# A change to a kernel

A Trainium2 kernel in raw Bass. Each change is traced through the code before it is run; then its result is given, and at the end why.

## The inputs

The reference program's inputs, by name, type and shape:

~~~text
x: float32 [32, 128, 256]
ctx_1024: float32 [32, 128, 256]
condB_tau: float32 [32]
fside_BxS2_0: float32 [32, 128]
condB_pt: float32 [32]
_lenS2: int32 [32]
L0_xcond_Wq: float32 [256, 256]
L0_xcond_bq: float32 [256]
L0_xcond_Wk: float32 [256, 256]
L0_xcond_bk: float32 [256]
L0_xcond_Wv: float32 [256, 256]
L0_xcond_bv: float32 [256]
L0_xcond_Wo: float32 [256, 256]
L0_xcond_bo: float32 [256]
L0_ffn_gate: float32 [256, 8]
L0_ffn_W1: float32 [8, 256, 1024]
L0_ffn_b1: float32 [8, 1024]
L0_ffn_W2: float32 [8, 1024, 256]
L0_ffn_b2: float32 [8, 256]
L0_ffn_Ws1: float32 [256, 1024]
L0_ffn_bs1: float32 [1024]
L0_ffn_Ws2: float32 [1024, 256]
L0_ffn_bs2: float32 [256]
L1_xcond_Wq: float32 [256, 256]
L1_xcond_bq: float32 [256]
L1_xcond_Wk: float32 [256, 256]
L1_xcond_bk: float32 [256]
L1_xcond_Wv: float32 [256, 256]
L1_xcond_bv: float32 [256]
L1_xcond_Wo: float32 [256, 256]
L1_xcond_bo: float32 [256]
L1_ffn_w_gate: float32 [1024, 256]
L1_ffn_w_up: float32 [1024, 256]
L1_ffn_w_down: float32 [256, 1024]
L2_xcond_W_a: float32 [256, 256]
L2_xcond_W_c: float32 [256, 512]
L2_ffn_bn_gamma: float32 [256]
L2_ffn_bn_beta: float32 [256]
L2_ffn_w_q: float32 [2048, 256]
L2_ffn_keys_p: float32 [8, 64, 2, 128]
L2_ffn_down: float32 [16384, 256]
L2_ffn_up: float32 [16384, 256]
L3_xcond_Wq: float32 [256, 256]
L3_xcond_bq: float32 [256]
L3_xcond_Wk: float32 [256, 256]
L3_xcond_bk: float32 [256]
L3_xcond_Wv: float32 [256, 256]
L3_xcond_bv: float32 [256]
L3_xcond_Wo: float32 [256, 256]
L3_xcond_bo: float32 [256]
L3_ffn_gate_w: float32 [8, 256]
L3_ffn_expert_w: float32 [8, 256, 256]
~~~

## The kernel

This version passes the check below. Parts that the changes do not touch are left out, as marked.

~~~python
from contextlib import ExitStack
import concourse.bass as bass
from concourse import mybir
ALU = mybir.AluOpType
ACT = mybir.ActivationFunctionType
F32 = mybir.dt.float32
BF16 = mybir.dt.bfloat16
F16 = mybir.dt.float16
I32 = mybir.dt.int32
U32 = mybir.dt.uint32
AX_X = mybir.AxisListType.X
P = 128
TILES = 32
# ... lines 14 to 67 left out
    def wait_full(self, eng, turn, use):
        eng.wait_ge(self.full, turn * self.per + self.at[use] + 1)
# ... lines 70 to 94 left out
def attention(nc, keep, tag, w, ctxT, following, load_first=False, integers=None):
    with ExitStack() as ctx:
# ... lines 97 to 99 left out
            return keep["semaphore"](f"{tag}_{name}")
        def bank(name):
            return ctx.enter_context(nc.psum_tensor(f"{tag}_ps_{name}", [P, 512], F32))
        X, MV, ident, marks = keep["X"], keep["MV"], keep["ident"], keep["marks"]
        wq, wk, wv, wo, bq, bk, bv, bo = (w.at[n] for n in ("wq", "wk", "wv", "wo", "bq", "bk", "bv", "bo"))
        rstd = sb("rstd", [P, TILES])
        nmr = sb("nmr", [P, TILES])
# ... lines 107 to 117 left out
        xn = sb("xn", [P, G, D])
# ... lines 119 to 142 left out
        xn_ready, xt_full, xt_taken = sem("xn_ready"), sem("xt_full"), sem("xt_taken")
# ... lines 144 to 151 left out
        block = ctx.enter_context(nc.Block())
        @block.sync
        def _(sp):
            def load(g):
                s = g % 2
                sp.dma_start(ctx_t[:, s, :, :], ctx_v[:, :, g * GT:(g + 1) * GT]).then_inc(ctx_loaded[s], 16)
                sp.dma_start(tau[:, s, :], keep["tau"][:, g * GT:(g + 1) * GT]).then_inc(ctx_loaded[s], 16)
                sp.dma_start(delta[:, s, :], keep["delta"][:, g * GT:(g + 1) * GT]).then_inc(ctx_loaded[s], 16)
            load(0)
            if load_first:
                w.load(sp)
            load(1)
            following.load(sp)
            for g in range(2, GROUPS):
                sp.wait_ge(v_full, 2 * (g - 2) + 2)
                sp.wait_ge(k_ready, KC * (g - 2) + KC)
                sp.wait_ge(delta_ready, g - 1)
                load(g)
        @block.scalar
        def _(act):
# ... lines 172 to 177 left out
            def norm(g):
                for u in range(G):
                    t = g * G + u
                    ins = act.activation(xn[:, u:u + 1, :], X[:, t:t + 1, :], ACT.Identity,
                                         scale=rstd[:, t:t + 1], bias=nmr[:, t:t + 1])
                ins.then_inc(xn_ready, 1)
# ... lines 184 to 207 left out
            def group(g, s):
                more = not is_last(g)
# ... lines 210 to 240 left out
            act.activation(rstd[:, :], MV[:, :, 1], ACT.Sqrt, bias=keep["eps"][:, 0:1]).then_inc(rstd_sq, 1)
# ... lines 242 to 257 left out
        def _(pool):
# ... lines 259 to 278 left out
            def rows(t, parity):
# ... lines 280 to 282 left out
                pool.tensor_tensor(tmp[:, parity:parity + 1, :], x,
                                   bo2[:, :].rearrange("p (a n) -> p a n", a=1), ALU.add).then_inc(tmp_ready, 1)
                pool.wait_ge(tmp_ready, t + 1)
                pool.wait_ge(y_taken, t + 1)
                pool.tensor_tensor(x, y[:, parity, :].rearrange("p (a n) -> p a n", a=1),
                                   tmp[:, parity:parity + 1, :], ALU.add).then_inc(x_ready, 1)
            def group(g, s):
                more = not is_last(g)
# ... lines 291 to 308 left out
        def _(pe):
# ... lines 310 to 316 left out
            def columns(g, n, dst):
                pe.wait_ge(xn_ready, g + 1)
# ... lines 319 to 393 left out
            def group(g, s):
                more = not is_last(g)
# ... lines 396 to 470 left out
        def _(dve):
# ... lines 472 to 516 left out
            for k in range(KC):
                dve.tensor_scalar(bvw[:, k, :], ident[:, :], 0.0, bv[:, k:k + 1], ALU.mult, ALU.add).then_inc(bvw_ready, 1)
# ... lines 519 to 522 left out
            dve.reciprocal(rstd[:, :], rstd[:, :]).then_inc(rstd_ready, 1)
            dve.wait_ge(rstd_ready, 1)
            dve.scalar_tensor_tensor(nmr[:, :], MV[:, :, 0], -1.0, rstd[:, :], ALU.mult, ALU.mult).then_inc(norm_ready, 1)
            dve.wait_ge(bo_full, 1)
            dve.tensor_tensor(bo2[:, :], ps_m[:, 0:D], bo[:, :], ALU.add).then_inc(bo_taken, 1)
# ... lines 528 to 533 left out
ROUND = 12582912.0
TOTALS_AT = 4 * G + 1
ROUND_FROM = TOTALS_AT + 1
class BitWeights:
# ... lines 538 to 548 left out
        self.wmean = sb("wmean", [P, 4])
# ... lines 550 to 552 left out
            keep["semaphore"]("bq_consts"), keep["semaphore"]("bq_sums_ready"), keep["semaphore"]("bq_summed"))
        self.mean_link, self.scales_ready = keep["semaphore"]("bq_mean_link"), keep["semaphore"]("bq_scales_ready")
        self.shifted, self.whole, self.clipped = (
            keep["semaphore"]("bq_shifted"), keep["semaphore"]("bq_whole"), keep["semaphore"]("bq_clipped"))
    def constants(self, pool):
        pool.memset(self.ones[:, :], 1.0).then_inc(self.consts, 1)
        pool.memset(self.wmean[:, :], 0.0).then_inc(self.consts, 1)
        pool.memset(self.shift[:, 0:1], ROUND).then_inc(self.consts, 1)
        pool.memset(self.shift[:, 1:2], -ROUND).then_inc(self.consts, 1)
# ... lines 562 to 573 left out
    def scales(self, dve, src):
        dve.wait_ge(self.consts, 4)
        dve.wait_ge(self.summed, 1)
        dve.tensor_scalar(self.wmean[:, 0:3], src, 1.0 / (D * INNER), 1e-5, ALU.mult, ALU.max).then_inc(
            self.mean_link, 1)
        dve.wait_ge(self.mean_link, 1)
        dve.reciprocal(self.wscale[:, :], self.wmean[:, 0:3]).then_inc(self.scales_ready, 1)
# ... lines 581 to 605 left out
def layer_norm_scale(act, dve, keep, rstd, sq, done):
    if act is not None:
        act.activation(rstd[:, :], keep["MV"][:, :, 1], ACT.Sqrt, bias=keep["eps"][:, 0:1]).then_inc(sq, 1)
    if dve is not None:
        dve.wait_ge(sq, 1)
        dve.reciprocal(rstd[:, :], rstd[:, :]).then_inc(done, 1)
        dve.wait_ge(done, 1)
def shared_ffn(nc, keep, w, probs, idx, row_dram, sum_dram, load_held, following):
# ... lines 614 to 618 left out
    with ExitStack() as ctx:
# ... lines 620 to 622 left out
            return keep["semaphore"](f"{tag}_{name}")
        X, MV, ident = keep["X"], keep["MV"], keep["ident"]
        w1, w2, gate, b1, b2 = (w.at[n] for n in ("w1", "w2", "gate", "b1", "b2"))
        rstd = sb("rstd", [P, TILES])
# ... lines 627 to 635 left out
        before = sb("before", [P, P])
# ... lines 637 to 679 left out
        xn_ready, probs_ready, probs_stored = sem("xn_ready"), sem("probs_ready"), sem("probs_stored")
# ... lines 681 to 689 left out
        block = ctx.enter_context(nc.Block())
# ... lines 691 to 697 left out
        def _(sp):
            following.load(sp)
            for g in range(GROUPS):
                sp.wait_ge(xn_ready, (g + 1) * G)
                sp.dma_start(row_v[:, g * G:(g + 1) * G, 0:D], row[:, g % 2, :, :]).then_inc(row_stored[g % 2], 16)
            sp.wait_ge(probs_ready, 1)
            sp.dma_start(row_v[:, :, D:ROW], probs[:, :, :]).then_inc(probs_stored, 16)
            for g in range(GROUPS):
                sp.wait_ge(sum_ready, g + 1)
                sp.dma_start(sum_v[:, g * G:(g + 1) * G, :], new[:, :, :]).then_inc(sum_stored, 16)
                if g in (1, 2):
                    load_held(sp, g - 1)
            for s in range(2):
                sp.wait_ge(row_stored[s], 16 * (GROUPS // 2))
            sp.wait_ge(probs_stored, 16)
            sp.wait_ge(sum_stored, 16 * GROUPS)
        @block.gpsimd
        def _(pool):
            pool.memset(ones[:, :], 1.0).then_inc(pool_link, 1)
            pool.memset(carry[:, :], 1.0).then_inc(pool_link, 1)
            pool.wait_ge(pool_link, 2)
            pool.affine_select(out=before[:, :], in_=ones[:, :], compare_op=ALU.is_gt, fill=0.0, base=0,
                               pattern=[[1, P]], channel_multiplier=-1).then_inc(consts, 1)
            pool.memset(carry[:, :].rearrange("p (e t) -> p e t", e=EXPERTS)[:, :, 0:1], 0.0).then_inc(consts, 1)
            pool.iota(iota_i[:, :], [[1, P]], base=0, channel_multiplier=0).then_inc(pool_link, 1)
            pool.iota(part_i[:, :], [[0, 1]], base=0, channel_multiplier=1).then_inc(pool_link, 1)
            pool.iota(tile_i[:, :], [[0, EXPERTS], [1, TILES]], base=0, channel_multiplier=0).then_inc(pool_link, 1)
            pool.wait_ge(pool_link, 5)
            pool.tensor_copy(iota[:, :], iota_i[:, :]).then_inc(consts, 1)
            pool.tensor_copy(iota_b[:, :], iota_i[:, :]).then_inc(consts, 1)
            pool.tensor_copy(part[:, :], part_i[:, :]).then_inc(consts, 1)
            pool.tensor_copy(tile_f[:, :], tile_i[:, :]).then_inc(consts, 1)
        @block.scalar
        def _(act):
            layer_norm_scale(act, None, keep, rstd, rstd_sq, rstd_done)
            w.wait(act)
            def columns(g):
                for i in range(2):
                    first.wait_full(act, g, f"xt{i}")
                    at = g * GT + i * 256
                    first.take(act.activation(xnT[:, :, at:at + 256],
                                              first.bank(f"xt{i}")[:, :].rearrange("p (k n) -> p k n", k=KC),
                                              ACT.Copy), f"xt{i}")
            columns(0)
            for g in range(GROUPS):
                for c in range(HCH):
                    main.wait_full(act, g, f"up{c}")
                    main.take(act.activation(hT[:, c, :], main.bank(f"up{c}")[:, :], ACT.Gelu_apprx_tanh,
                                             bias=b1[:, c:c + 1]), f"up{c}")
                    if g == 0 and c < GROUPS - 1:
                        columns(c + 1)
                if g == 0:
                    act.wait_ge(lg_shifted, 1)
                    act.activation(lg[:, :, :], lg[:, :, :], ACT.Exp).then_inc(lg_exp, 1)
        @block.tensor
        def _(pe):
# ... lines 754 to 756 left out
            def columns(g):
                for i in range(2):
                    first.claim(pe, g, f"xt{i}")
                    for u in (2 * i, 2 * i + 1):
                        pe.wait_ge(xn_ready, g * G + u + 1)
# ... lines 762 to 830 left out
        def _(dve):
            layer_norm_scale(None, dve, keep, rstd, rstd_sq, rstd_done)
            w.wait(dve)
            def norm(g):
                if g >= 2:
                    dve.wait_ge(row_stored[g % 2], g // 2 * 16)
                    first.wait_full(dve, g - 2, "xt1")
                for u in range(G):
                    t = g * G + u
                    dve.tensor_scalar(row[:, g % 2, u, :], X[:, t, :], MV[:, t, 0:1], rstd[:, t:t + 1], ALU.subtract,
                                      ALU.mult).then_inc(xn_ready, 1)
            def gate_softmax():
# ... lines 843 to 847 left out
                dve.tensor_tensor(lg[:, :, :], ps_lg, lmx[:, :].rearrange("p (t a) -> p t a", a=1).broadcast_to(each),
                                  ALU.subtract).then_inc(lg_shifted, 1)
                dve.wait_ge(lg_exp, 1)
                link.inc(dve.tensor_reduce(lsum[:, :], lg[:, :, :], AX_X, ALU.add))
# ... lines 852 to 854 left out
                dve.tensor_tensor(probs[:, :, :], lg[:, :, :],
                                  lsum[:, :].rearrange("p (t a) -> p t a", a=1).broadcast_to(each),
                                  ALU.mult).then_inc(probs_ready, 1)
                link.close()
            def add_rows(g, u):
# ... lines 860 to 863 left out
                main.take(dve.tensor_tensor(tmp[:, u, :], main.bank(f"y{u}")[:, 0:D], b2[:, :], ALU.add), f"y{u}")
                main.wait_taken(dve, g, f"y{u}")
                dve.tensor_tensor(new[:, u, :], X[:, t, :], tmp[:, u, :], ALU.add).then_inc(sum_link, 1)
# ... lines 867 to 869 left out
            def wide(v):
                return v.rearrange("p (e a) -> p e a", a=1).broadcast_to([P, EXPERTS, TILES])
# ... lines 872 to 887 left out
            def try_bits(b):
                link = links[b]
                link.inc(dve.tensor_tensor(cand[:, :, :], bits[:, :, :], thr[:, :].rearrange(
                    "p (a e) -> p a e", a=1).broadcast_to([P, 3, EXPERTS]), ALU.bitwise_or))
                link.wait(dve)
                link.inc(dve.tensor_tensor(
                    flags[:, :, :, :], pe_t[:, :, :].rearrange("p (a e) t -> p a e t", a=1).broadcast_to(three),
                    cand[:, :, :].bitcast(F32).rearrange("p n (e a) -> p n e a", a=1).broadcast_to(three), ALU.is_ge))
                link.wait(dve)
                dve.tensor_reduce(counts[:, :, :], flags[:, :, :, :], AX_X, ALU.add).then_inc(part_ready, 1)
            def settle_bits(b):
# ... lines 899 to 902 left out
                link.inc(dve.tensor_reduce(reached[:, :], hit[:, :, :].rearrange("p n e -> p e n"), AX_X, ALU.add))
# ... lines 904 to 911 left out
            def flag_tokens():
# ... lines 913 to 915 left out
                dve.tensor_reduce(count[:, :], flag[:, :, :], AX_X, ALU.add).then_inc(part_ready, 1)
            def rank(n):
                dve.wait_ge(summed, n)
                step(dve.tensor_copy(tot[:, :], ps_b))
                step(dve.tensor_tensor_scan(inc_s[:, :], carry[:, :], tot[:, :], 0.0, ALU.mult, ALU.add))
                step(dve.tensor_tensor(inc_s[:, :], inc_s[:, :], tot[:, :], ALU.subtract))
                step(dve.tensor_tensor(pos[:, :], ps_a, inc_s[:, :], ALU.add))
            def choose():
                dve.wait_ge(counted, ROUNDS + 1)
                step(dve.tensor_scalar(need[:, :], ps_c[:, 0, :], -1.0, float(CAPACITY), ALU.mult, ALU.add))
# ... lines 926 to 929 left out
                step(dve.tensor_tensor(chosen[:, :], pos[:, :], flag[:, :, :].rearrange("p e t -> p (e t)"), ALU.add))
                dve.sem_inc(flags_ready, 1)
            def places():
# ... lines 933 to 939 left out
                step(dve.tensor_tensor(oh[:, :, :], hi[:, :].rearrange("p (n a) -> p n a", a=1).broadcast_to(four),
                                       iota[:, 0:SLOTS].rearrange("p (a c) -> p a c", a=1).broadcast_to(four),
                                       ALU.is_equal))
                step(dve.tensor_tensor(oh[:, :, :], oh[:, :, :],
                                       chosen[:, :].rearrange("p (n a) -> p n a", a=1).broadcast_to(four), ALU.mult))
                step(dve.tensor_scalar(rhs[:, :, 0:SLOTS], oh[:, :, :], part[:, 0:1], None, ALU.mult))
                step(dve.tensor_tensor(rhs[:, :, SLOTS:2 * SLOTS], oh[:, :, :],
                                       tile_f[:, :].rearrange("p (n a) -> p n a", a=1).broadcast_to(four), ALU.mult))
            def spread(n):
# ... lines 949 to 952 left out
                dve.tensor_tensor(lohot[:, n % 2, :, :],
                                  iota_b[:, :].rearrange("p (a c) -> p a c", a=1).broadcast_to(each),
                                  lo[:, at:at + PIECE].rearrange("p (t a) -> p t a", a=1).broadcast_to(each),
                                  ALU.is_equal).then_inc(lohot_ready, 1)
            def slot(g, k):
# ... lines 958 to 970 left out
                if PIECES - 1 in pieces_at(g, k):
                    dve.wait_ge(placed, PIECES)
                    step(dve.tensor_copy(half[:, :, :], ps_i[:, :, 0:SLOTS]))
                    step(dve.scalar_tensor_tensor(idx[:, :, :], ps_i[:, :, SLOTS:2 * SLOTS], float(P), half[:, :, :],
                                                  ALU.mult, ALU.add))
            for g in range(GROUPS):
                norm(g)
# ... lines 978 to 998 left out
def routed_ffn(nc, keep, w, held, idx, row_dram, sum_dram):
    tag = "ro"
    with ExitStack() as ctx:
# ... lines 1002 to 1004 left out
            return keep["semaphore"](f"{tag}_{name}")
        X, MV, ident = keep["X"], keep["MV"], keep["ident"]
# ... lines 1007 to 1027 left out
        block = ctx.enter_context(nc.Block())
        @block.sync
        def _(sp):
            for i in range(1, EXPERTS // 2):
                for s in range(2):
                    sp.wait_ge(y_ready, (i - 1) * 2 + s + 2)
                    load_expert(sp, w, held, s, i * 2 + s)
            sp.wait_ge(scattered, 16 * SLOTS * EXPERTS)
            for q in range(4):
                part = slice(q * TILES // 4, (q + 1) * TILES // 4)
                sp.dma_start(X[:, part, :], sum_v[:, part, :]).then_inc(x_loaded[q], 16)
        @block.gpsimd
        def _(pool):
# ... lines 1041 to 1048 left out
            def turn(i, last):
                for s in range(2):
# ... lines 1051 to 1054 left out
                    for c in range(SLOTS):
                        pool.indirect_dma_start(out=sum_dram[:, :], in_=y[:, s, c, :], in_offset=None,
                                                out_offset=bass.IndirectOffsetOnAxis(ap=tok[:, s, c:c + 1], axis=0),
                                                compute_op=ALU.add).then_inc(scattered, 16)
# ... lines 1059 to 1063 left out
        def _(act):
            def columns(e):
                for n in range(2):
                    first.wait_full(act, e, f"xt{n}")
                    first.take(act.activation(xnT[:, :, n * 256:(n + 1) * 256],
                                              first.bank(f"xt{n}")[:, :].rearrange("p (k n) -> p k n", k=KC),
                                              ACT.Copy), f"xt{n}")
            def turn(i, last):
                for s in range(2):
                    e = i * 2 + s
                    act.wait_ge(w_loaded[s], i * 64 + 64)
                    for c in range(HCH):
                        main.wait_full(act, e, f"up{c}")
                        main.take(act.activation(hT[:, c, :], main.bank(f"up{c}")[:, :], ACT.Gelu_apprx_tanh,
                                                 bias=b1[:, s, c:c + 1]), f"up{c}")
                    if not (last and s == 1):
                        columns(e + 1)
            columns(0)
            for i in range(0, EXPERTS // 2):
                turn(i, i == EXPERTS // 2 - 1)
# ... lines 1084 to 1123 left out
        def _(dve):
# ... lines 1125 to 1127 left out
            for i in range(0, EXPERTS // 2):
                for s in range(2):
# ... lines 1130 to 1136 left out
                    for u in range(SLOTS):
                        main.wait_full(dve, e, f"y{u}")
                        main.take(dve.tensor_tensor(tmp[:, u, :], main.bank(f"y{u}")[:, 0:D], b2[:, s, :], ALU.add),
# ... lines 1140 to 1145 left out
            for t in range(TILES):
                if t % (TILES // 4) == 0:
                    dve.wait_ge(x_loaded[t // (TILES // 4)], 16)
                ins = dve.bn_stats(bst[:, t, :], X[:, t, :])
# ... lines 1150 to 1153 left out
def bit_ffn(nc, keep, integers, following):
    tag = "bf"
    with ExitStack() as ctx:
# ... lines 1157 to 1159 left out
            return keep["semaphore"](f"{tag}_{name}")
        X, MV, ident = keep["X"], keep["MV"], keep["ident"]
        wmean = integers.wmean
# ... lines 1163 to 1166 left out
        rstd = sb("rstd", [P, TILES])
        nmr = sb("nmr", [P, TILES])
        xn = sb("xn", [P, 2, D])
        xqT = sb("xqT", [P, 2, KC, P], BF16)
        amx = sb("amx", [P, 2, 2])
        asc = sb("asc", [P, 2, 2])
        dq = sb("dq", [P, 2, 4])
# ... lines 1174 to 1180 left out
        xt = Ring(f"{tag}_xt", sem, banks[4:5], ["xt"])
# ... lines 1182 to 1184 left out
        nmr_ready = sem("nmr_ready")
        xn_ready, xr_ready, dq_ready = sem("xn_ready"), sem("xr_ready"), sem("dq_ready")
        asc_ready, hr_ready, h_link, row_link = sem("asc_ready"), sem("hr_ready"), sem("h_link"), sem("row_link")
        block = ctx.enter_context(nc.Block())
        @block.sync
        def _(sp):
            following.load(sp)
        @block.scalar
        def _(act):
            def norm(t):
                act.activation(xn[:, t % 2, :], X[:, t, :], ACT.Identity, scale=rstd[:, t:t + 1],
                               bias=nmr[:, t:t + 1]).then_inc(xn_ready, 1)
            def x_columns(t):
                xt.wait_full(act, t, "xt")
                xt.take(act.activation(xqT[:, t % 2, :, :], xt.bank("xt")[:, 0:D].rearrange("p (k n) -> p k n", k=KC),
                                       ACT.Identity, bias=shift[:, 1:2]), "xt")
            def gates(t):
                act.wait_ge(dq_ready, t + 1)
                for n in range(2):
                    gu.wait_full(act, t, f"g{n}")
                    gu.take(act.activation(gt[:, t % 2, n * 512:(n + 1) * 512], gu.bank(f"g{n}")[:, :], ACT.Silu,
                                           scale=dq[:, t % 2, 0:1]), f"g{n}")
            def h_rounded(t):
                act.wait_ge(asc_ready, t + 1)
                act.activation(hr[:, :], h[:, t % 2, :], ACT.Identity, scale=asc[:, t % 2, 1:2],
                               bias=shift[:, 0:1]).then_inc(hr_ready, 1)
            def h_columns(t):
                for n in range(2):
                    ht.wait_full(act, t, f"ht{n}")
                    ht.take(act.activation(hqT[:, 4 * n:4 * n + 4, :], ht.bank(f"ht{n}")[:, :].rearrange(
                        "p (k n) -> p k n", k=4), ACT.Identity, bias=shift[:, 1:2]), f"ht{n}")
            act.activation(rstd[:, :], MV[:, :, 1], ACT.Sqrt, bias=keep["eps"][:, 0:1]).then_inc(rstd_sq, 1)
            act.wait_ge(nmr_ready, 1)
            norm(0)
            norm(1)
# ... lines 1220 to 1235 stand in the diff
                r.start_empty(pe)
            def x_columns(t):
                xt.claim(pe, t, "xt")
                pe.wait_ge(xr_ready, t + 1)
                for k in range(KC):
                    ins = pe.transpose(xt.bank("xt")[:, k * P:(k + 1) * P], xn[:, t % 2, k * P:(k + 1) * P],
                                       ident[:, :])
                xt.filled(ins)
            def gates_and_ups(t):
                xt.wait_taken(pe, t, "xt")
                for a, wt in (("g", wg), ("u", wu)):
                    for n in range(2):
                        gu.claim(pe, t, f"{a}{n}")
                        for k in range(KC):
                            ins = pe.matmul(gu.bank(f"{a}{n}")[:, :], xqT[:, t % 2, k, :], wt[:, k, n * 512:(n + 1) * 512],
                                            start=(k == 0), stop=(k == KC - 1))
                        gu.filled(ins)
            def h_columns(t):
                pe.wait_ge(hr_ready, t + 1)
                for n in range(2):
                    ht.claim(pe, t, f"ht{n}")
                    for k in range(4):
                        at = (4 * n + k) * P
                        ins = pe.transpose(ht.bank(f"ht{n}")[:, k * P:(k + 1) * P], hr[:, at:at + P], ident[:, :])
                    ht.filled(ins)
# ... lines 1261 to 1273 left out
            for t in range(TILES):
                h_columns(t)
# ... lines 1276 to 1281 left out
        def _(dve):
# ... lines 1283 to 1287 left out
            def largest(src, s, a):
                return dve.tensor_reduce(amx[:, s, a:a + 1], src, AX_X, ALU.max, apply_absolute_value=True)
            def factors(s, at, inc):
                inc(dve.tensor_scalar(amx[:, s, at], amx[:, s, at], 1e-5, 1.0 / 127.0, ALU.max, ALU.mult))
                return dve.reciprocal(asc[:, s, at], amx[:, s, at])
            def x_rounded(t):
                dve.tensor_scalar(xn[:, t % 2, :], xn[:, t % 2, :], asc[:, t % 2, 0:1], ROUND, ALU.mult,
                                  ALU.add).then_inc(xr_ready, 1)
            def dequants(s):
                return dve.tensor_tensor(dq[:, s, :].rearrange("p (a b) -> p a b", a=2),
                                         wmean[:, :].rearrange("p (a b) -> p a b", a=2),
                                         amx[:, s, :].rearrange("p (a b) -> p a b", b=1).broadcast_to([P, 2, 2]), ALU.mult)
            dve.wait_ge(rstd_sq, 1)
            step(dve.reciprocal(rstd[:, :], rstd[:, :]))
            dve.scalar_tensor_tensor(nmr[:, :], MV[:, :, 0], -1.0, rstd[:, :], ALU.mult, ALU.mult).then_inc(nmr_ready, 1)
            dve.memset(amx[:, :, :], 1.0).then_inc(setup, 1)
            done[0] += 1
            dve.wait_ge(setup, done[0])
            for t in range(2):
                dve.wait_ge(xn_ready, t + 1)
                step(largest(xn[:, t, :], t, 0))
                step(factors(t, slice(0, 1), step))
                x_rounded(t)
                dequants(t).then_inc(dq_ready, 1)
            dve.wait_ge(dq_ready, 2)
            def finish(t):
                link = Tally(row_link, t, 2)
                ys.wait_full(dve, t, "y")
                ys.take(dve.scalar_tensor_tensor(X[:, t, :], ys.bank("y")[:, 0:D], dq[:, t % 2, 2:3], X[:, t, :],
                                                 ALU.mult, ALU.add), "y")
                ys.wait_taken(dve, t, "y")
                link.wait(dve)
                link.inc(dve.bn_stats(bst[:, :], X[:, t, :]))
# ... lines 1321 to 1323 left out
            for t in range(TILES):
                s, more = t % 2, t + 2 < TILES
                link = Tally(h_link, t, 3)
                for n in range(2):
                    gu.wait_taken(dve, t, f"g{n}")
                    gu.wait_full(dve, t, f"u{n}")
                    if n == 0 and t >= 2:
                        dve.wait_ge(hr_ready, t - 1)
                    gu.take(dve.scalar_tensor_tensor(h[:, s, n * 512:(n + 1) * 512], gu.bank(f"u{n}")[:, :],
                                                     dq[:, s, 1:2], gt[:, s, n * 512:(n + 1) * 512], ALU.mult,
                                                     ALU.mult), f"u{n}")
                dve.wait_ge(dq_ready, t + 2)
                if more:
                    dve.wait_ge(xn_ready, t + 3)
                    link.inc(largest(xn[:, s, :], s, 0))
                else:
                    dve.sem_inc(h_link, 1)
                    link.n += 1
                for n in range(2):
                    gu.wait_taken(dve, t, f"u{n}")
                link.inc(largest(h[:, s, :], s, 1))
                link.wait(dve)
                def scaled(ins):
# ... lines 1347 to 1356 stand in the diff
            dve.wait_ge(dq_ready, TILES + 2)
            finish(TILES - 1)
WINDOW = 16.0
DEV_POW = 128.0
MASKED = 1e9
def windowed_attention(nc, keep, w, ctxT, following):
    tag = "wa"
    with ExitStack() as ctx:
        def sb(name, shape, dt=F32):
            return ctx.enter_context(nc.sbuf_tensor(f"{tag}_{name}", shape, dt))
        def sem(name):
            return keep["semaphore"](f"{tag}_{name}")
        X, MV, ident = keep["X"], keep["MV"], keep["ident"]
        waT, wc, pt, len_i = (w.at[n] for n in ("waT", "wc", "pt", "len"))
        first_key = sb("first_key", [P, TILES])
        last = sb("last", [P, TILES])
        neg_pt = sb("neg_pt", [P, TILES])
        iota_i = sb("iota_i", [P, P], I32)
        iota = sb("iota", [P, P])
        rstd = sb("rstd", [P, TILES])
# ... lines 1377 to 1379 left out
        xn = sb("xn", [P, G, D])
# ... lines 1381 to 1393 left out
        xt = Ring(f"{tag}_xt", sem, banks[2:4], ["xt0", "xt1"])
# ... lines 1395 to 1398 left out
        xn_ready, gauss_sq, gauss_ready = sem("xn_ready"), sem("gauss_sq"), sem("gauss_ready")
# ... lines 1400 to 1402 left out
        block = ctx.enter_context(nc.Block())
        @block.sync
        def _(sp):
            for g in range(2):
                sp.dma_start(ctx_t[:, g, :, :], ctxT_v[:, :, g * GT:(g + 1) * GT]).then_inc(ctx_loaded[g], 16)
            following.load(sp)
            for g in range(2, GROUPS):
                cp.wait_full(sp, g - 2, "v1")
                sp.dma_start(ctx_t[:, g % 2, :, :], ctxT_v[:, :, g * GT:(g + 1) * GT]).then_inc(ctx_loaded[g % 2], 16)
        @block.gpsimd
        def _(pool):
            pool.iota(iota_i[:, :], [[1, P]], base=0, channel_multiplier=0).then_inc(pool_link, 1)
            pool.wait_ge(pool_link, 1)
            pool.tensor_copy(iota[:, :], iota_i[:, :]).then_inc(consts, 1)
        @block.scalar
        def _(act):
# ... lines 1419 to 1460 left out
            layer_norm_scale(act, None, keep, rstd, rstd_sq, None)
# ... lines 1462 to 1480 left out
        def _(pe):
# ... lines 1482 to 1500 left out
            def columns(g):
                for n in range(2):
                    xt.claim(pe, g, f"xt{n}")
                    for u in (2 * n, 2 * n + 1):
                        pe.wait_ge(xn_ready, g * G + u + 1)
                        for k in range(KC):
                            at = k * 256 + (u % 2) * P
                            ins = pe.transpose(xt.bank(f"xt{n}")[:, at:at + P], xn[:, u, k * P:(k + 1) * P],
# ... lines 1509 to 1556 left out
        def _(dve):
            def norm(g):
                if g >= 1:
                    xt.wait_full(dve, g - 1, "xt1")
                for u in range(G):
                    t = g * G + u
                    dve.tensor_scalar(xn[:, u:u + 1, :], X[:, t:t + 1, :], MV[:, t, 0:1],
                                      rstd[:, t:t + 1], ALU.subtract, ALU.mult).then_inc(xn_ready, 1)
# ... lines 1565 to 1580 left out
            def maxima(g):
# ... lines 1582 to 1587 left out
                link.inc(dve.tensor_tensor(sc[:, :, :], sc[:, :, :], low[:, :, :], ALU.add))
# ... lines 1589 to 1603 left out
            def rows(g):
                link = Tally(row_link, g, 3 * G)
                for u in range(G):
                    t = g * G + u
                    ys.wait_taken(dve, g, f"y{u // 2}")
                    link.inc(dve.tensor_tensor(X[:, t, :], th[:, g % 2, u, :], X[:, t, :], ALU.add))
                    finish_rows(dve, keep, link, t, bst)
                link.close()
            layer_norm_scale(None, dve, keep, rstd, rstd_sq, setup)
            norm(0)
# ... lines 1614 to 1618 left out
            dve.scalar_tensor_tensor(last[:, :], pt[:, :], WINDOW, last[:, :], ALU.add, ALU.min).then_inc(setup, 1)
# ... lines 1620 to 1622 left out
            norm(1)
# ... lines 1624 to 1626 left out
            for g in range(GROUPS):
                if g + 2 < GROUPS:
                    norm(g + 2)
# ... lines 1630 to 1649 left out
PAIRS = TILES // 2
UNITS = ECH // 2
def product_key_experts(nc, keep, w, experts_w, x_dram):
    tag = "pk"
    with ExitStack() as ctx:
# ... lines 1655 to 1657 left out
            return keep["semaphore"](f"{tag}_{name}")
        X, MV, ident = keep["X"], keep["MV"], keep["ident"]
        XT = X[:, :, :].rearrange("p (a u) d -> p a (u d)", u=2).rearrange("p a (k n) -> p a k n", k=KC)
# ... lines 1661 to 1663 left out
        rstd = sb("rstd", [P, TILES])
        gamma = sb("gamma", [P, KC])
        beta = sb("beta", [P, KC])
        xn = sb("xn", [P, G, D])
# ... lines 1668 to 1708 left out
        xt = Ring(f"{tag}_xt", sem, wts.banks, ["xt0", "xt1"])
# ... lines 1710 to 1713 left out
        rstd_sq, setup, xn_ready, stats = sem("rstd_sq"), sem("setup"), sem("xn_ready"), sem("stats")
# ... lines 1715 to 1728 left out
        block = ctx.enter_context(nc.Block())
        @block.sync
        def _(sp):
            for g in range(GROUPS):
                at = slice(g * G * D, (g + 1) * G * D)
                sp.dma_start(x_dram[:, at], X[:, g * G:(g + 1) * G, :].rearrange("p a n -> p (a n)")).then_inc(
                    x_stored[g], 16)
                if g == 1:
                    for dst, src in ((wq, w["wq"]), (keys, w["keys"]), (gamma[:, :], w["gamma"]),
                                     (beta[:, :], w["beta"])):
                        sp.dma_start(dst, src).then_inc(w_loaded, 16)
            for t in range(TILES):
                if t % G == 0:
                    sp.wait_ge(x_stored[t // G], 16)
                if t >= 2:
                    tail.wait_taken(sp, t - 2, "y")
                sp.dma_start(xo[:, t % 2, :], x_dram[:, t * D:(t + 1) * D]).then_inc(xo_loaded[t % 2], 16)
        @block.gpsimd
        def _(pool):
            pool.iota(iota_i[:, :], [[1, P]], base=0, channel_multiplier=0).then_inc(pool_link, 1)
            pool.wait_ge(pool_link, 1)
            pool.tensor_copy(iota[:, :], iota_i[:, :]).then_inc(consts, 1)
            pool.tensor_copy(iota_h[:, :], iota_i[:, :]).then_inc(consts, 1)
            pool.tensor_copy(identh[:, :], ident[:, :]).then_inc(consts, 1)
            pool.memset(sel[:, :, :], 0.0).then_inc(pool_link, 1)
            pool.wait_ge(pool_link, 2)
            for r in range(2):
                pool.tensor_copy(sel[:, r, r:P:2], ident[:, r:P:2]).then_inc(consts, 1)
            for t in range(0, TILES):
                for b in range(NB):
                    pool.wait_ge(hihot_ready, t * NB + b + 1)
                    buf = b % HOT_BUFS
                    hi = hihot[:, buf, :, :].rearrange("p j (a c) -> p j a c", a=1).broadcast_to([P, TP, 2, ECH])
                    for n in range(2):
                        sig2 = sigs[:, n, b * TB:(b + 1) * TB].rearrange("p (j r a) -> p j r a", r=2, a=1)
                        ins = pool.tensor_tensor(hisig[:, buf, n, :, :, :], hi,
                                                 sig2.broadcast_to([P, TP, 2, ECH]), ALU.mult)
                    ins.then_inc(hot_ready, 1)
        @block.scalar
        def _(act):
# ... lines 1769 to 1772 left out
            def norm(t):
                for k in range(KC):
                    ins = act.activation(xb[:, t % 2, k, :], XT[:, t // 2, k, t % 2 * P:(t % 2 + 1) * P], ACT.Identity,
                                         scale=bn[:, k, 0:1], bias=bn[:, k, 1:2])
                ins.then_inc(xb_ready, 1)
            def columns(g):
                act.wait_ge(x_stored[g], 16)
                for n in range(2):
                    at = g * G + 2 * n
                    xt.wait_full(act, g, f"xt{n}")
                    xt.take(act.activation(X[:, at:at + 2, :].rearrange("p a n -> p (a n)"), xt.bank(f"xt{n}")[:, :],
                                           ACT.Copy), f"xt{n}")
            layer_norm_scale(act, None, keep, rstd, rstd_sq, None)
# ... lines 1786 to 1796 left out
            norm(0)
            for c in range(GROUPS - 1, UNITS):
                hidden(0, c)
            for t in range(TILES):
                p, s = t // 2, t % 2
                if t + 1 < TILES:
                    norm(t + 1)
# ... lines 1804 to 1813 left out
        def _(pe):
            for r in (sims, cols, tail, hid, wts, xt):
                r.start_empty(pe)
            def columns(g):
                for n in range(2):
                    xt.claim(pe, g, f"xt{n}")
                    for u in (2 * n, 2 * n + 1):
                        pe.wait_ge(xn_ready, g * G + u + 1)
                        for k in range(KC):
                            at = k * D + (u % 2) * P
                            ins = pe.transpose(xt.bank(f"xt{n}")[:, at:at + P], xn[:, u, k * P:(k + 1) * P],
# ... lines 1825 to 1864 left out
            def tile(t):
                p, s = t // 2, t % 2
                more, ahead = t + 1 < TILES, p + 1 < PAIRS
                if more:
# ... lines 1869 to 1891 left out
                for c in range(ECH):
                    if more and c == PICKED_AT:
# ... lines 1894 to 1914 left out
        def _(dve):
            PICK_LINKS, ROW_LINKS = 14, 2
            def norm(g):
                for u in range(G):
                    t = g * G + u
                    if g:
                        xt.wait_full(dve, g - 1, f"xt{u // 2}")
                    dve.tensor_scalar(xn[:, u, :], X[:, t, :], MV[:, t, 0:1], rstd[:, t:t + 1], ALU.subtract,
                                      ALU.mult).then_inc(xn_ready, 1)
# ... lines 1924 to 1940 left out
            def picks(t):
# ... lines 1942 to 1948 left out
                link.inc(dve.tensor_tensor(pair4,
                                           best[:, 0, :, :].rearrange("p h (i a) -> p h i a", a=1).broadcast_to(shape4),
                                           best[:, 1, :, :].rearrange("p h (a j) -> p h a j", a=1).broadcast_to(shape4),
                                           ALU.add))
# ... lines 1953 to 1969 left out
                link.inc(dve.tensor_tensor(hot[:, :, :, :].rearrange("p n k a -> p (n k) a"),
                                           half_f[:, :, :].rearrange("p n (k a) -> p (n k) a", a=1).broadcast_to(wide),
                                           iota[:, 0:PK_TOP].rearrange("p (a b) -> p a b", a=1).broadcast_to(wide),
                                           ALU.is_equal))
                link.wait(dve)
                for n in range(2):
                    h4 = hot[:, n, :, :].rearrange("p (h k) a -> p h k a", h=PK_HEADS)
                    ins = dve.tensor_tensor(h4, h4, best_f[:, n, :, :].rearrange(
                        "p h (b a) -> p h b a", b=1).broadcast_to([P, PK_HEADS, PK_TOP, PK_TOP]), ALU.mult)
                link.inc(ins)
                link.wait(dve)
                link.inc(dve.tensor_reduce(key[:, :, :], hot[:, :, :, :], AX_X, ALU.add))
                link.wait(dve)
                link.inc(dve.scalar_tensor_tensor(eid[:, :], key[:, 0, :], float(PK_KEYS), key[:, 1, :], ALU.mult,
                                                  ALU.add))
# ... lines 1985 to 2003 left out
            def spread(t, b):
                buf = b % HOT_BUFS
                def against(n, width):
                    each = [P, TP, width]
                    part = cols.bank("cols")[:, n * PICKS + b * TP:n * PICKS + (b + 1) * TP]
                    return (iota_h[:, 0:width].rearrange("p (a c) -> p a c", a=1).broadcast_to(each),
                            part.rearrange("p (j a) -> p j a", a=1).broadcast_to(each), ALU.is_equal)
# ... lines 2011 to 2041 left out
            def turn(i, last):
                for s in range(2):
                    t = i * 2 + s
                    more = not (last and s == 1)
# ... lines 2046 to 2078 left out
def top2_experts(nc, keep, w, out):
    tag = "mo"
    with ExitStack() as ctx:
# ... lines 2082 to 2084 left out
            return keep["semaphore"](f"{tag}_{name}")
        X, MV, ident = keep["X"], keep["MV"], keep["ident"]
# ... lines 2087 to 2089 left out
        rstd = sb("rstd", [P, TILES])
        xn = sb("xn", [P, G, D])
# ... lines 2092 to 2109 left out
        xn_ready = sem("xn_ready")
# ... lines 2111 to 2117 left out
        block = ctx.enter_context(nc.Block())
        @block.sync
        def _(sp):
            for g in range(0, GROUPS):
                sp.wait_ge(acc_ready, g + 1)
                sp.dma_start(out_v[:, bass.ds(g * G, G), :], acc[:, 1, :, :]).then_inc(stored, 16)
            sp.wait_ge(stored, 16 * (GROUPS + 1))
        @block.gpsimd
        def _(pool):
            pool.iota(iota_i[:, :], [[1, MOE]], base=0, channel_multiplier=0).then_inc(pool_link, 1)
            pool.wait_ge(pool_link, 1)
            pool.tensor_copy(iota[:, :], iota_i[:, :]).then_inc(consts, 1)
        @block.scalar
        def _(act):
            def columns_and_gate(g, s):
                for n in range(2):
                    first.wait_full(act, g, f"xt{n}")
                    first.take(act.activation(xnT[:, s, :, n * 256:(n + 1) * 256],
                                              first.bank(f"xt{n}")[:, :].rearrange("p (k n) -> p k n", k=KC),
                                              ACT.Copy), f"xt{n}")
                act.wait_ge(diff_ready, g + 1)
                act.activation(e2[:, :], e2[:, :], ACT.Exp).then_inc(e2_ready, 1)
            def turn(g, s, more):
                if more:
                    columns_and_gate(g + 1, 1 - s)
            layer_norm_scale(act, None, keep, rstd, rstd_sq, None)
            columns_and_gate(0, 0)
            turns(act, turn)
        @block.tensor
        def _(pe):
# ... lines 2148 to 2150 left out
            def columns(g):
                for n in range(2):
                    first.claim(pe, g, f"xt{n}")
                    for u in (2 * n, 2 * n + 1):
                        pe.wait_ge(xn_ready, g * G + u + 1)
# ... lines 2156 to 2188 left out
        def _(dve):
# ... lines 2190 to 2192 left out
            def norm(g):
                if not (isinstance(g, int) and g == 0):
                    first.wait_full(dve, g - 1, "xt1")
                for u in range(G):
                    t = g * G + u
                    dve.tensor_scalar(xn[:, u:u + 1, :], X[:, t:t + 1, :], MV[:, t, 0:1],
                                      rstd[:, t:t + 1], ALU.subtract, ALU.mult).then_inc(xn_ready, 1)
# ... lines 2200 to 2266 left out
def build(nc, a, out):
    with ExitStack() as ctx:
        def sb(name, shape, dt=F32):
            return ctx.enter_context(nc.sbuf_tensor(name, shape, dt))
        keep = {"X": sb("X", [P, TILES, D]), "MV": sb("MV", [P, TILES, 2]), "ident": sb("ident", [P, P]),
                "eps": sb("eps", [P, 1]), "marks": sb("marks", [P, 4]), "tau": a["tau"], "delta": a["delta"]}
        X, MV, ident = keep["X"], keep["MV"], keep["ident"]
# ... lines 2274 to 2281 left out
        keep["semaphore"] = semaphore
# ... lines 2283 to 2291 left out
        with ExitStack() as c2:
# ... lines 2293 to 2299 left out
            def _(sp):
                for q in range(4):
                    part = slice(q * TILES // 4, (q + 1) * TILES // 4)
                    sp.dma_start(X[:, part, :], a["x"].rearrange("t p d -> p t d")[:, part, :]).then_inc(
                        x_loaded[q], 16)
                sp.dma_start(keep["marks"][:, :], a["marks"]).then_inc(c_loaded, 16)
                att_w.load(sp)
                sp.wait_ge(c_loaded, 16)
            @block.gpsimd
            def _(pool):
                pool.memset(ident[:, :], 0.0).then_inc(id_zero, 1)
                pool.memset(keep["eps"][:, :], LN_EPS)
                pool.wait_ge(id_zero, 1)
                pool.affine_select(out=ident[:, :], in_=ident[:, :], compare_op=ALU.not_equal, fill=1.0,
                                   base=0, pattern=[[-1, P]], channel_multiplier=1)
            @block.vector
            def _(dve):
                for t in range(TILES):
                    if t % (TILES // 4) == 0:
                        dve.wait_ge(x_loaded[t // (TILES // 4)], 16)
                    ins = dve.bn_stats(bst[:, t, :], X[:, t, :])
                ins.then_inc(start_link, 1)
                dve.wait_ge(start_link, 1)
                for t in range(TILES):
                    dve.bn_aggr(MV[:, t, :], bst[:, t, :])
# ... lines 2325 to 2430 left out
~~~

## The check

Each version is built for the chip and then run in the instruction-level simulator with its race detector on. The run must end, and the outputs must be finite and agree with the reference within bounds. A version can fail by a data race, a semaphore race, a deadlock, NaN or inf, wrong values, a read of memory that it has not written, or a refusal by the build. The simulator fills memory that was never written with NaN and refuses most reads of bytes that still belong to an earlier tile.

## Change 1, to the kernel above

~~~diff
--- before.py
+++ after.py
@@ -1220,16 +1220,37 @@
             x_columns(0)
             gates(0)
             x_columns(1)
-            norm(2)
             for t in range(TILES):
                 if t + 1 < TILES:
                     gates(t + 1)
                 h_rounded(t)
                 if t + 2 < TILES:
                     x_columns(t + 2)
+                h_columns(t)
+        @block.gpsimd
+        def _(pool):
+            def norm(t):
+                xt.wait_full(pool, t - 2, "xt")
+                pool.tensor_scalar(xn[:, t % 2, :], X[:, t, :], rstd[:, t:t + 1], nmr[:, t:t + 1], ALU.mult,
+                                   ALU.add).then_inc(xn_ready, 1)
+            def x_rounded(t):
+                pool.tensor_scalar(xn[:, t % 2, :], xn[:, t % 2, :], asc[:, t % 2, 0:1], ROUND, ALU.mult,
+                                   ALU.add).then_inc(xr_ready, 1)
+            def dequants(s):
+                pool.tensor_tensor(dq[:, s, :].rearrange("p (a b) -> p a b", a=2),
+                                   wmean[:, :].rearrange("p (a b) -> p a b", a=2),
+                                   amx[:, s, :].rearrange("p (a b) -> p a b", b=1).broadcast_to([P, 2, 2]),
+                                   ALU.mult).then_inc(dq_ready, 1)
+            pool.wait_ge(nmr_ready, 1)
+            pool.wait_ge(dq_ready, 2)
+            norm(2)
+            for t in range(TILES):
                 if t + 3 < TILES:
                     norm(t + 3)
-                h_columns(t)
+                pool.wait_ge(asc_ready, t + 1)
+                if t + 2 < TILES:
+                    x_rounded(t + 2)
+                dequants(t % 2)
         @block.tensor
         def _(pe):
             for r in (gu, xt, ht, ys):
@@ -1347,10 +1368,6 @@
                     link.inc(ins)
                     link.wait(dve)
                 factors(s, slice(0, 2), scaled).then_inc(asc_ready, 1)
-                dve.wait_ge(asc_ready, t + 1)
-                if more:
-                    x_rounded(t + 2)
-                dequants(s).then_inc(dq_ready, 1)
                 if t >= 1:
                     finish(t - 1)
                 link.close()
~~~

### Trace

1. The hunks, in order.
   - Hunk 1, ScalarE: `norm(2)` and the loop's `norm(t + 3)` go. `h_columns(t)` stays last in the loop body.
   - Hunk 1, new GpSimd stream: `norm` (reads X, rstd, nmr; writes `xn[:, t % 2]`; waits xt full; increments xn_ready), `x_rounded` (xn in place with asc; xr_ready), `dequants` (wmean, amx to dq; dq_ready).
   - Hunk 2, VectorE: the wait on asc_ready, `x_rounded(t + 2)` and `dequants(s)` leave the main loop. The two setup trips keep theirs. No buffer or semaphore is added.

2. Legality. Every new operand (xn, X, rstd, nmr, asc, amx, dq, wmean) is an SBUF tensor. The Trainium skill's PSUM page says GpSimd cannot touch PSUM, so `xt.wait_full(pool, t - 2, "xt")` needs a look: it only issues `eng.wait_ge(self.full, ...)`, with no bank access. The scalars are fp32 `[P, 1]` columns or immediates. `dequants` uses the same views as before: dq [P,2,2], wmean [P,2,2], amx broadcast to [P,2,2]. Nothing printed makes these forms illegal on this engine.

3. Values of the moved norm. ScalarE computed `scale*X + bias` with rstd and nmr; the new line does `X * rstd + nmr` by `ALU.mult, ALU.add`. That is the same affine form. nmr is -mean*rstd, and `pool.wait_ge(nmr_ready, 1)` covers it. rstd is finished by `step(dve.reciprocal(rstd...))` before nmr is issued.

4. Is xn_ready met by increments of two engines in an unordered way? ScalarE gives 1 and 2 through `norm(0)` and `norm(1)`. Pool waits for `dq_ready` 2, which VectorE reaches only after waiting `xn_ready` t + 1 = 2 in the second setup trip. So `norm(2)` gives the third. VectorE at t=0 waits for 3, at t=10 for 13, at t=29 for 32. Pool issues norm(2), norm(3) up to norm(31): 30 more, total 32. The counts agree.

5. dq_ready: setup gives 2 and Pool then gives one per trip. VectorE's `dve.wait_ge(dq_ready, t + 2)` asks 2 at t=0, 3 at t=1 (dequants of trip 0) and 33 at t=31. The last wait, TILES + 2 = 34, equals 2 + 32. xr_ready: VectorE gives 1 and 2. Can Pool's `x_rounded(2)` increment overtake them? Before it, `norm(3)` waits for xt full of tile 1. PE fills that after `pe.wait_ge(xr_ready, t + 1)` with value 2. So both earlier increments have landed.

6. xn slots, write after read. `norm(2)` writes slot 0. Its earlier readers are VectorE's `largest` and rounding of tile 0, and PE's transposes. xt full 0 is incremented by the last transpose, after xr_ready 1. `norm(3)` writes slot 1 after xt full 1. In trip 10, `norm(13)` writes slot 1 after xt full of tile 11. That fill depends on xr_ready 12, hence on Pool's own `x_rounded(11)` of trip 9, and that in turn came after VectorE's `largest` of tile 11. Trip 28 issues `norm(31)` on xt full 29. All are closed by the same wait.

7. Same-engine read after write on Pool: does `x_rounded(t + 2)` read what `norm(t + 2)` wrote with no wait between? At t=0 the chain is norm(2), xn_ready 3, VectorE `dve.wait_ge(xn_ready, t + 3)`, `largest(xn[:, 0])`, `link.wait(dve)`, `factors(...)` incrementing asc_ready to 1, then Pool's `pool.wait_ge(asc_ready, t + 1)`. So norm(2) is complete, and so is the `largest` read of the bytes about to be overwritten. The skill's GPSIMD page warns that consecutive Pool instructions are no barrier between cores. The semaphore chain covers it, and each partition is read by the core that wrote it.

8. amx and asc into Pool. `factors` updates amx through `inc(...)`; with `scaled`, the printed tail `link.inc(ins)`, `link.wait(dve)` completes it before the reciprocal. The reciprocal carries asc_ready. Pool waits for t + 1, so both are ready. At t=30 and 31 no new x maximum exists, but the amx column 0 is still finite, so dq columns 0 and 1 are finite and unused.

9. The removed `dve.wait_ge(asc_ready, t + 1)`: what did it guard for VectorE? It guarded the read of asc by x_rounded, which has left, and completion of the reciprocal before amx and asc are rewritten. At trip t+2 VectorE rewrites amx[s] by `largest`, after waiting dq_ready t + 4. That count comes from Pool trip t+1, which waited asc_ready t + 2. So the reciprocal of trip t and Pool's dequants read of amx[s] are both over. For asc[s], Pool's `x_rounded(t + 2)` is over because `ups` of tile t+2 needed its transposes through xr_ready t + 3. ScalarE's read in `h_rounded(t)` is closed by `dve.wait_ge(hr_ready, t - 1)` at trip t+2, which is hr_ready t + 1.

10. dq slots. Pool's dequants in trip t writes all four columns of dq[s].
    - ScalarE's `gates(t)` reads column 0. VectorE waits `gu.wait_taken(dve, t, f"g{n}")` before it reaches asc_ready t + 1.
    - VectorE's ups read column 1, closed by `gu.wait_taken(dve, t, f"u{n}")` before asc_ready.
    - `finish(t - 2)` reads column 2. It is issued in trip t-1 with `ys.wait_taken(dve, t, "y")` inside, before asc_ready of trip t.
    For reads after the write, `finish(t - 1)` in trip t follows the wait for dq_ready t + 2, the count after Pool trip t-1. `finish(31)` follows 34. Ups of tile t+2 need t + 3, which VectorE waited for in trip t+1. `gates(t + 2)` waits for dq_ready t + 3 itself.

11. X. Pool reads X[:, t] in norm, while `finish(t)` rewrites it in trip t+1. norm(t) fed xn_ready, asc, the rounding and the matmuls of tile t, all earlier than that. Closed by data flow.

12. Deadlock. Pool trip t first waits xt full t+1, then asc_ready t + 1. VectorE trip t needs xn_ready t + 3 and dq_ready t + 2, both from Pool trip t-1 or, at t=0, from before the loop (Pool's norm(2) and VectorE's own setup dequants). The fill of tile t+1 needs xr_ready t + 2, from Pool trip t-1, and ScalarE's take of tile t. PE's loop after `h_columns(t)` is left out, but the old ScalarE took xt of tile t+1 before it issued `norm(t + 2)`, and VectorE's trip t needed that norm. The new norm(t + 2) asks only xt full of tile t, and norm(t + 3) asks only tile t+1, which the old order also needed by then. None of these edges between Pool and VectorE points forward in trips.

13. Tally of h_link: 3 per trip remains `largest` or `sem_inc`, the second `largest`, and `scaled`. None of the removed instructions touched it. Its two waits still stand before and inside `factors`.

14. The riskiest new access is `x_rounded(t + 2)` on Pool, overwriting xn in place after VectorE's `largest`. It is closed by `link.wait(dve)` ahead of the asc_ready increment and by `pool.wait_ge(asc_ready, t + 1)`. The remaining doubt is a build rule for these GpSimd forms, and the left-out PE lines. The printed lines show each handoff ordered and the counts matching, so a pass is expected.

Verdict before the run: it passes the check (chance of passing: 88 in 100).

### Result

The version passed the check.

## Why change 1 passed

A near version failed with a semaphore race:

~~~text
SemaphoreRace: Pool (I-13057) increments semaphore 170:bf_xn_ready from 2 to 3 and is not ordered after DVE (I-14487)'s wait for it >= 2, which can be met by Activation (I-12636) (incremented it to 2) and also by this update: on hardware the wait may pass after either.
~~~

From that version to this one:

~~~diff
--- before.py
+++ after.py
@@ -1243,4 +1243,5 @@
                                    ALU.mult).then_inc(dq_ready, 1)
             pool.wait_ge(nmr_ready, 1)
+            pool.wait_ge(dq_ready, 2)
             norm(2)
             for t in range(TILES):
~~~

`xn_ready` now has two incrementing engines. ScalarE's `norm(0)` and `norm(1)` give the first two; Pool's `norm(2)` gives the third. VectorE's second setup trip waits with `dve.wait_ge(xn_ready, t + 1)` for 2 before it reads slot 1.

In the near version Pool started `norm(2)` after `nmr_ready` 1 and the xt fill of tile 0. That fill needs only `xr_ready` 1, which follows VectorE's wait for 1. Nothing tied Pool to ScalarE's `norm(1)` or to VectorE's wait for 2. The message names this pair: Pool's increment from 2 to 3 against DVE's wait for >= 2. Counts carry no owner, so tiles 0 and 2 could pass that wait while slot 1 was unfinished (not run as such).

`pool.wait_ge(dq_ready, 2)` closes it. Only the second setup `dequants(t).then_inc(dq_ready, 1)` brings `dq_ready` to 2. VectorE issues it after passing its wait for 2, so both ScalarE increments have landed too. The rule behind the message: an increment that could also meet a wait must be ordered after that wait or after the increments that the wait counted.

In the kernel before the change ScalarE made every `xn_ready` increment, so the count followed one in-order engine. The later handoffs go through `asc_ready`, `dq_ready` and the xt fills.

The trace in hindsight. The forecast was right. Step 4 decided it: it asked about two engines incrementing `xn_ready` and closed the question with the `dq_ready` 2 wait, the one line the near version lacks. The recount agrees: 2 + 30 = 32 on `xn_ready`, 2 + 32 = 34 on `dq_ready`. Step 14 placed the greatest risk at `x_rounded(t + 2)`, while the near run broke at `norm(2)`. Steps 12 and 14 leaned on PE loop lines left out, and step 2 left a build rule open; the pass settles both for build and simulator, and nothing about the chip.

To carry over. When part of a stream moves to another engine but keeps incrementing the same semaphore, check that the new engine's first increment is ordered after every wait that the old engine's last increments were meant to satisfy, or after those increments; a data wait on an earlier tile may not do it.
